# A change to a kernel

A Trainium2 kernel in raw Bass. Each change is traced through the code before it is run; then its result is given, and at the end why.

## The inputs

From the reference program:

~~~python
kernel_name = 'mk_conv_attn_hybrid_d2_conv_nchw128_r2_bd0cf8'
~~~

The reference program's inputs, by name, type and shape:

~~~text
x: float32 [16, 64, 56, 56]
L0_conv_w2: float32 [64, 64, 1, 3]
L0_conv_p6w: float32 [1, 64, 7, 1]
L0_conv_w7: float32 [64, 1, 1, 5]
L0_conv_w8: float32 [64, 1, 5, 5]
L0_conv_p9w: float32 [1, 1, 7, 64]
L1_attn_mask: bool [4, 2048]
L1_attn_wq_w: float32 [1024, 64]
L1_attn_wq_b: float32 [1024]
L1_attn_wk_w: float32 [1024, 64]
L1_attn_wk_b: float32 [1024]
L1_attn_wv_w: float32 [1024, 64]
L1_attn_wv_b: float32 [1024]
L1_attn_dense_w: float32 [64, 1024]
L1_attn_dense_b: float32 [64]
L1_ffn_gate_w: float32 [32, 64]
L1_ffn_gate_b: float32 [32]
L1_ffn_weight1: float32 [32, 65, 256]
L1_ffn_weight2: float32 [32, 257, 64]
~~~

## The kernel

This version passes the check below. Parts that the changes do not touch are left out, as marked.

~~~python
import math
import concourse.bass as bass
from concourse import mybir
from contextlib import ExitStack
F32, F16, BF16 = mybir.dt.float32, mybir.dt.float16, mybir.dt.bfloat16
ALU = mybir.AluOpType
ACT = mybir.ActivationFunctionType
AX = mybir.AxisListType
P = 128
IMAGES, C, H, W = 16, 64, 56, 56
S = H * W
PAIRS = IMAGES // 2
HEADS = 16
FEAT = HEADS * C
NCHUNK = FEAT // P
ROWS = 8
PIX = ROWS * W
NPIX = S // PIX
TILES = (S + P - 1) // P
LAST = S - (TILES - 1) * P
GROUP = 2 * PIX // P
GROUPS = [(g, min(GROUP, TILES - g)) for g in range(0, TILES, GROUP)]
NG = len(GROUPS)
SUB = PIX // 2
COLGROUP = 8
STEPS = 2 * NPIX
EXPERTS, HIDDEN = 32, 256
PADH, PITCH = H + 8, W + 6
GSIZE = 4 + PADH * PITCH + 8
PADH2, PADW2 = H + 6, W + 4
SPLIT = PITCH // 2
COLS = SPLIT + 6
HALFP = 2 * H
COLGROUPS = [(g, min(COLGROUP, COLS - g)) for g in range(0, COLS, COLGROUP)]
STRIP = 32
TURN = STRIP // 2
# ... lines 37 to 43 stand in the diff
SCALE_TILES = [None, None, 9, 10]
SPLIT_TILES = [None, None, 11, 12]
UTS_TILES = [None, 2, 13, 15]
DIAGONALS = 8
HALVES = (slice(0, C), slice(C, P))
CORR_SCALE = -1.0 / math.sqrt(S * 7 * C)
# ... lines 50 to 62 stand in the diff
CONV_PARTS += [((H - ROWS, H - ROWS // 2), ROWS // 2)]
def slot_of_step(j, lag):
    return j >= lag and (j - lag) % 4 == 0 and (j - lag) // 4 < STEPS
def tile_rows(t):
    return LAST if t == TILES - 1 else P
class Signal:
    def __init__(self, sem, per_pair, setup=0, unit=1):
        self.sem, self.per, self.setup, self.unit = sem, per_pair, setup, unit
    def first(self, n):
        return self.sem, n * self.unit
    def at(self, pair, n):
        return self.sem, pair * (self.per * self.unit) + (self.setup + n) * self.unit
    def after(self, n):
        return self.sem, (self.setup + PAIRS * self.per + n) * self.unit
def program(nc, x, w2, p6w, w7, w8, p9w, wq_w, wq_b, wk_w, wk_b, wv_w, wv_b, dense_w, dense_b,
# ... lines 78 to 80 left out
    with ctx:
# ... lines 82 to 84 left out
        def signal(name, per_pair=0, setup=0, unit=1):
            return Signal(ctx.enter_context(nc.semaphore(name)), per_pair, setup, unit)
        arena = sb("arena", [P, S + GSIZE + PADH2 * PADW2])
        X = arena[:, 0:S]
        G = arena[:, S:S + GSIZE]
        def g_window(row, col, rows):
            at = 4 + row * PITCH + col
            return G[:, at:at + rows * PITCH].rearrange("p (h w) -> p h w", w=PITCH)[:, :, 0:W]
        T2 = arena[:, S + GSIZE:].rearrange("p (h w) -> p h w", w=PADW2)
        QSIZE = NCHUNK * PIX
        region = sb("region", [P, COLS * P + 2 * S])
        Q = [region[:, i * QSIZE:(i + 1) * QSIZE].rearrange("p (c n) -> p c n", n=PIX) for i in range(3)]
        UCOL = region[:, 0:COLS * P].rearrange("p (j c) -> p j c", c=P)
        un1 = region[:, 0:TILES * P]
        E = region[:, QSIZE:QSIZE + 2 * FEAT].rearrange("p (b f) -> p b f", b=2)
# ... lines 100 to 104 left out
        Y = sb("Y", [P, S])
# ... lines 106 to 113 left out
        U2 = plane[:, :]
        small = sb("small", [P, S])
        MW = [small[:, i * FEAT:(1 + i) * FEAT].rearrange("p (c o) -> p c o", o=P) for i in range(2)]
        KK = [small[:, 2 * FEAT + i * NCHUNK * STRIP:2 * FEAT + (i + 1) * NCHUNK * STRIP]
# ... lines 118 to 123 stand in the diff
        D7 = sb("D7", [P, C])
        W2T = sb("W2T", [P, 3, P])
        P9T = sb("P9T", [P, 7, C])
        L10 = sb("L10", [P, 7, C])
# ... lines 128 to 137 left out
        DS = sb("DS", [P, PIX])
        OS = sb("OS", [P, 2, PIX])
# ... lines 140 to 143 left out
        W8C = sb("W8C", [P, 25])
# ... lines 145 to 149 left out
        BS = sb("BS", [P, NPIX, 6])
# ... lines 151 to 159 left out
        def front_uses(first=0):
            return [(("t2", n), misc()) for n in range(first, NPIX)]
        def back_uses(routing):
            uses = [(("ucol", g), misc()) for g in range(len(COLGROUPS))]
            uses += [("t3", "D")]
            uses += [(("wt", g), misc()) for g in range(2)] if routing else []
            uses += [("t3t", misc())] + ([("pool", "E")] if routing else [])
            for g in range(NG):
                uses += [(("conv", g), misc())]
                uses += [(("yt", g - 1), misc())] if g in (1, 2) else []
                uses += [(("uts", i, 0), misc()) for i in range(2)] if g == 2 else []
            return uses
        def pair_uses(last):
            uses = []
            for k in range(KTILES):
                uses += [(("kp", k), "AB"[k % 2])]
                uses += [(("yt", YT_TILES.index(k)), "C")] if k in YT_TILES else []
                uses += [(("kv", 0, 0), "C")] if k == 2 else []
                if k in UTS_TILES:
                    uses += [(("uts", i, UTS_TILES.index(k)), "DE"[i]) for i in range(2)]
                uses += [("gmean", "D")] if k == MEAN_TILE and not last else []
                uses += [("gvar", "E")] if k == VAR_TILE and not last else []
                uses += [(("kv", 1, 0), "D"), (("kv", 1, 1), "E")] if k == TILES else []
# ... lines 183 to 194 stand in the diff
            return uses + ([(("wt", g), misc()) for g in range(2)] + [("pool", "D")] if last
                           else back_uses(True))
        final_uses = [("hid", "A")] + [(("eo", g), "BC"[g % 2]) for g in range(2)]
        final_uses += [(("add", q, n), "ABC"[(q * NPIX + n) % 3]) for q in range(PAIRS) for n in range(NPIX)]
        spans = {
            "setup": [(k, misc()) for k in ("wk", "wq", "wd", "vd", "w2", "gw")]
            + [("gmean", misc()), ("gvar", misc())] + front_uses() + back_uses(False),
            "loop": pair_uses(False), "last": pair_uses(True), "final": final_uses}
        order, base = {}, {}
        count = dict.fromkeys("ABCDE", 0)
        for span, uses in spans.items():
            base[span] = dict(count)
            for key, a in uses:
                count[a] += 1
                order[span, key] = (a, count[a] - base[span][a])
            if span == "loop":
                per_pair = {a: count[a] - base[span][a] for a in "ABCDE"}
                count = {a: base[span][a] + (PAIRS - 1) * per_pair[a] for a in "ABCDE"}
# ... lines 213 to 215 left out
        class Here:
            def __init__(self, span, pair=0):
                self.span, self.pair = span, pair
            def value(self, a, n):
                if self.span == "loop":
                    return self.pair * per_pair[a] + (base["loop"][a] + n)
                return base[self.span][a] + n
            def area(self, key):
                return ps[order[self.span, key][0]]
            def room(self, key):
                a, n = order[self.span, key]
                return emptied_s[a].sem, self.value(a, n - 1 + spare[a])
            def filled(self, key):
                a, n = order[self.span, key]
                return filled_s[a].sem, self.value(a, n)
            def emptied(self, key):
                a, n = order[self.span, key]
                return emptied_s[a].sem, self.value(a, n + spare[a])
            def all_emptied(self, keys):
                return list({order[self.span, k][0]: self.emptied(k) for k in keys}.values())
            def all_before(self, which="ABC"):
                return [(emptied_s[a].sem, self.value(a, spare[a])) for a in which]
            def fill(self, key):
                return filled_s[order[self.span, key][0]].sem, 1
            def empty(self, key):
                return emptied_s[order[self.span, key][0]].sem, 1
# ... lines 242 to 245 left out
        def passed(eng):
            eng.sem_inc(waits_passed.sem, 1)
        loaded = signal("loaded", setup=1, unit=16 * 26)
        zeroed = signal("zeroed", setup=1)
        vstep = signal("vstep", per_pair=VLOOP, setup=VSETUP)
        prepared = signal("prepared", setup=4)
        x_loaded = signal("x_loaded", 1, unit=16)
# ... lines 253 to 258 stand in the diff
        ln2_sums = signal("ln2_sums", NG)
        ln2_std = signal("ln2_std", NG)
        un1_ready = signal("un1_ready", NG)
        un2_ready = signal("un2_ready", NG)
        u_high = signal("u_high", NG)
        u_split = signal("u_split", NG)
# ... lines 265 to 267 left out
        q_used = signal("q_used", 3 * STEPS)
        eq_ready = signal("eq_ready", 4 * STEPS)
        recip_ready = signal("recip_ready", STEPS)
        gstep = signal("gstep", 3 * STEPS)
        split_ready = signal("split_ready", STEPS)
# ... lines 273 to 277 left out
        w_stored = signal("w_stored", 1, setup=1, unit=16)
# ... lines 279 to 320 left out
        def _(sp):
# ... lines 322 to 338 left out
            sp.dma_start(X, x_v[0:P, :]).then_inc(x_loaded.sem, 16)
            sp.wait_ge(*zeroed.first(1))
# ... lines 341 to 344 left out
            def pair_of_images(here):
# ... lines 346 to 349 left out
                if here.span == "loop":
                    sp.dma_start(X, x_v[bass.ds((pair + 1) * P, P), :]).then_inc(x_loaded.sem, 16)
                else:
                    sp.dma_start(W1S, weight1.rearrange("e d h -> d e h")).then_inc(w1_loaded.sem, 16)
                sp.wait_ge(*here.emptied(("fold", NPIX - 1)))
# ... lines 355 to 362 left out
            end = Here("final")
            def last_load(k):
# ... lines 365 to 367 left out
                if k == BACK:
                    sp.wait_ge(*end.emptied("hid"))
# ... lines 370 to 378 left out
            sp.wait_ge(*Here("last").emptied("pool"))
# ... lines 380 to 391 left out
            for first, half in ((0, C), (2, 0), (4, C), (6, 0)):
                for i in range(2):
                    at, qs = half + i * EXPERTS, slice(first, first + 2)
                    sp.dma_start(OD[at:at + EXPERTS, qs, i * C:(i + 1) * C],
                                 o_v[i][:, qs]).then_inc(od_loaded.sem, 16)
            for k in range(PAIRS):
                b, n = last_buffer(k)
                q = LAST_ORDER[k]
                for w in end.all_emptied([("add", k, n) for n in range(NPIX)]):
                    sp.wait_ge(*w)
                sp.dma_start(out_v[q * P:(q + 1) * P, :], LT[b]).then_inc(last_out[b].sem, 16)
                if 2 <= k < PAIRS - BACK + 1:
                    last, turns = last_buffer(k - 1)
                    sp.wait_ge(*last_out[last].after(turns))
# ... lines 406 to 409 left out
        def _(pool):
# ... lines 411 to 422 left out
            pool.wait_ge(*loaded.first(1))
            def pair_of_images(here):
                pair = here.pair
                for k in range(KTILES):
                    i, t = divmod(k, TILES)
# ... lines 428 to 430 left out
                        pool.wait_ge(*products_done(k - 3, here))
                    r = tile_rows(t)
                    pool.tensor_tensor(
                        out=UA[0:r, k % 3], op=ALU.mult,
# ... lines 435 to 441 stand in the diff
                    passed(pool)
                    parts = RS3[:, s % 2]
                    pool.tensor_copy(parts, RR[:, 1]).then_inc(gstep.sem, 1)
                    pool.wait_ge(*gstep.at(pair, 3 * s + 1))
                    pool.tensor_tensor(out=RR[:, 2], in0=RR[:, 1], in1=parts,
                                       op=ALU.subtract).then_inc(gstep.sem, 1)
                    pool.wait_ge(*gstep.at(pair, 3 * s + 2))
                    passed(pool)
                    pool.tensor_copy(parts[32:64], RR[32:64, 2])
                    pool.tensor_copy(parts[64:96], RR[64:96, 2]).then_inc(gstep.sem, 1)
# ... lines 452 to 457 stand in the diff
            pool.wait_ge(*Here("last").emptied("pool"))
            pool.memset(OD, 0.0).then_inc(od_zeroed.sem, 1)
        @block.scalar
        def _(act):
            act.wait_ge(*zeroed.first(1))
            act.wait_ge(*loaded.first(1))
# ... lines 464 to 467 left out
            def front(here, chunks):
                for n in chunks:
                    key = ("t2", n)
                    act.wait_ge(*here.filled(key))
                    act.activation(T2[:, 3 + n * ROWS:3 + (n + 1) * ROWS, 2:2 + W],
                                   here.area(key)[:, 0:PIX].rearrange("p (h w) -> p h w", w=W),
                                   ACT.Copy).then_inc(*here.empty(key))
            def tokens(here, which, g):
                key, (t, m) = ({1: "yt", 2: "yt2"}[which], g), GROUPS[g]
                act.wait_ge(*here.filled(key))
                src = here.area(key)[:, 0:m * P].rearrange("p (t c) -> p t c", c=P)
                full = m if g < NG - 1 else m - 1
                ins = act.activation(UT[which][:, t:t + full, :], src[:, 0:full], ACT.Copy)
                if full < m:
                    ins = act.activation(UT[which][0:LAST, t + full, :], src[0:LAST, full], ACT.Copy)
                ins.then_inc(*here.empty(key))
            def deviations(sums, std, pair, g):
                act.wait_ge(*sums.at(pair, g + 1))
                act.activation(ST[:, g % 2, 2, :], ST[:, g % 2, 1, :], ACT.Sqrt, scale=1.0 / C,
                               bias=EPS[:, 0:1])\
                    .then_inc(std.sem, 1)
            def high_part(pair, g):
                t, m = GROUPS[g]
                act.wait_ge(*un1_ready.at(pair, g + 1))
                act.activation(UHL[:, 2 * t:2 * t + 2 * m, 0, :], UN[1][:, 2 * t:2 * t + 2 * m, :], ACT.Copy)\
                    .then_inc(u_high.sem, 1)
            def split_tokens(here, g):
                for i in range(2):
# ... lines 496 to 498 left out
                    act.activation(UTS[i][:, t * P:t * P + n], here.area(key)[:, 0:512].bitcast(F16)[:, 0:n],
                                   ACT.Copy).then_inc(*here.empty(key))
            def routing_weights(here):
                for g in range(2):
# ... lines 503 to 506 left out
                    ins = act.activation(WT[:, 16 * g:16 * g + full, :], src[:, 0:full], ACT.Copy)
                    if full < m:
                        ins = act.activation(WT[0:LAST, 16 * g + full, :], src[0:LAST, full], ACT.Copy)
                    ins.then_inc(*here.empty(key))
            def back(here, pair, routing):
                for g, (j, m) in enumerate(COLGROUPS):
                    key = ("ucol", g)
                    act.wait_ge(*here.filled(key))
                    act.activation(UCOL[0:HALFP, j:j + m, :],
                                   here.area(key)[0:HALFP, 0:m * P].rearrange("p (j c) -> p j c", c=P),
                                   ACT.Copy).then_inc(*here.empty(key))
# ... lines 518 to 524 left out
                    deviations(ln1_sums, ln1_std, pair, g)
                    high_part(pair, g)
            def shares(here):
                act.wait_ge(*lmax_ready.at(here.pair, 1))
                act.activation(EW, LG, ACT.Exp, bias=MX[:, 8:9], accum_out=MX[:, 9:10])\
# ... lines 530 to 535 stand in the diff
                    wide = FEAT // (1 + i)
                    act.wait_ge(*here.filled(key))
                    act.activation(AT[i][:, b * wide:(b + 1) * wide], here.area(key)[:, 0:wide], ACT.Copy)\
                        .then_inc(*here.empty(key))
            def pair_of_images(here):
                pair = here.pair
                for k in range(KTILES):
                    r = tile_rows(k % TILES)
                    act.wait_ge(*here.filled(("kp", k)))
                    act.activation(E[0:r, k % 2], here.area(("kp", k))[0:r, :], ACT.Exp,
# ... lines 546 to 555 left out
                    if k == VAR_TILE and here.span == "loop":
# ... lines 557 to 559 left out
                products_out(here, 1)
                for j in range(ALL_SLOTS):
                    if j < SLOTS:
                        key = ("qp", *divmod(j, 4))
                        act.wait_ge(*here.filled(key))
# ... lines 565 to 570 stand in the diff
                        deviations(ln2_sums, ln2_std, pair, LN2_SLOTS[j - 5])
                    if here.span == "loop" and j in FRONT_SLOTS:
                        front(here, [FRONT_SLOTS[j]])
                deviations(ln2_sums, ln2_std, pair, NG - 1)
                for g, (t, m) in enumerate(GROUPS):
                    key, n = ("u2", g), min(S - t * P, m * P)
                    act.wait_ge(*here.filled(key))
                    act.activation(U2[:, t * P:t * P + n], here.area(key)[:, 0:n], ACT.Copy)\
                        .then_inc(*here.empty(key))
                for n in range(NPIX):
                    key = ("lg", n)
                    act.wait_ge(*here.filled(key))
                    act.activation(LG[:, n * PIX:(n + 1) * PIX], here.area(key)[0:C, 0:PIX], ACT.Identity,
                                   bias=GBC[:, 0:1]).then_inc(*here.empty(key))
                if here.span == "loop":
# ... lines 586 to 589 left out
            start = Here("setup")
            act.wait_ge(*zeroed.first(2))
            group_norm(start)
            front(start, range(NPIX))
            back(start, 0, False)
            with act.Fori(0, PAIRS - 1) as pair:
                pair_of_images(Here("loop", pair))
            pair_of_images(Here("last", PAIRS - 1))
            end = Here("final")
            act.wait_ge(*end.filled("hid"))
            act.activation(HID, end.area("hid")[:, :].rearrange("p (a e b) -> p a e b", a=2, b=IMAGES),
                           ACT.Gelu).then_inc(*end.empty("hid"))
        @block.vector
        def _(dve):
            links = [0]
            now = [vstep.first]
# ... lines 606 to 611 left out
            dve.wait_ge(*zeroed.first(1))
            dve.wait_ge(*loaded.first(1))
# ... lines 614 to 633 left out
            for m in range(3):
                rows = slice(32 * m, 32 * m + 32)
                for j in range(2):
# ... lines 637 to 639 left out
                    link(dve.tensor_tensor(out=SEL[:, j, m, j, :].rearrange("p (g c h) -> p g c h", g=2, h=2),
                                           in0=rows_of_heads[:, 0, 0:2], in1=rows_of_heads[:, 1, 0:2],
                                           op=ALU.add))
            turns = IDN[:, :].rearrange("p (j a r) -> p j a r", a=2, r=TURN)
            link(dve.tensor_tensor(out=FOLD[:, :].rearrange("p (j r) -> p j r", r=TURN),
                                   in0=turns[:, :, 0], in1=turns[:, :, 1], op=ALU.add))
            link(dve.tensor_copy(BD[:, :, P], IDN[:, C - 1:C].broadcast_to([P, HEADS])))
            link(dve.tensor_copy(BD[:, :, P + 1], IDN[:, P - 1:P].broadcast_to([P, HEADS])))
            start = Here("setup")
# ... lines 649 to 669 left out
            dve.wait_ge(*zeroed.first(2))
            def group_norm(pair, n):
                if n == 0:
                    dve.wait_ge(*x_loaded.at(pair, 1))
                dve.bn_stats(out=BS[:, n, :], in_=X[:, n * PIX:(n + 1) * PIX]).then_inc(stats.sem, 1)
                if n == NPIX - 1:
                    dve.wait_ge(*stats.at(pair, NPIX))
                    passed(dve)
                    dve.bn_aggr(out=MV[:, 0:2], in_=BS[:, :, :]).then_inc(gn_mean.sem, 1)
            def group_norm_variance(here):
# ... lines 680 to 683 left out
                dve.tensor_tensor(out=MV[:, 5:6], in0=MV[:, 4:5], in1=MV[:, 1:2], op=ALU.add)\
                    .then_inc(*here.empty("gmean"))
            def group_norm_apply(here):
                dve.wait_ge(*here.emptied("gvar"))
                link(dve.reciprocal(MV[:, 7:8], MV[:, 6:7]))
# ... lines 689 to 707 stand in the diff
                        window, w = T2[:, row + 3:row + rows + 3, k:k + W], W7C
                        if k == 0:
                            for at in here.all_emptied([("t2", n) for n in range(2 * g, min(2 * g + 2, NPIX))]):
                                dve.wait_ge(*at)
                    chunk = X[:, row * W:(row + rows) * W].rearrange("p (h w) -> p h w", w=W)
                    dve.scalar_tensor_tensor(out=chunk, in0=window, scalar=w[:, k:k + 1], in1=chunk,
                                             op0=ALU.mult, op1=ALU.add).then_inc(taps_done.sem, 1)
                piece[0] = end
            def taps(here):
# ... lines 717 to 724 left out
                dve.tensor_tensor(out=L10[:, 3, :], in0=L10[:, 3, :], in1=D7[:, :], op=ALU.add)\
# ... lines 726 to 733 left out
            def conv_residual(here, pair, g):
                key, (parts, rows) = ("conv", g), CONV_PARTS[g]
                dve.wait_ge(*here.filled(key))
                if g == 0:
                    dve.wait_ge(*(taps_done.first(FIRST_PIECES) if here.span == "setup"
                                  else taps_done.at(pair, PIECES)))
                for b, row in enumerate(parts):
                    cut = slice(row * W, (row + rows) * W)
                    for i in range(2):
                        ins = dve.tensor_tensor(
                            out=Y[HALVES[i], cut], in0=here.area(key)[HALVES[i ^ b], i * 512:i * 512 + rows * W],
                            in1=X[HALVES[i], cut], op=ALU.add)
                ins.then_inc(*here.empty(key))
            def norm_part(here, which, sums, g, part):
                t, m = GROUPS[g]
                u = UN[which][:, 2 * t:2 * t + 2 * m, :]
                st = ST[:, g % 2, :, 0:2 * m]
                if part == 0:
                    dve.wait_ge(*here.emptied(({1: "yt", 2: "yt2"}[which], g)))
                    link(dve.tensor_reduce(out=st[:, 0], in_=u, axis=AX.X, op=ALU.add))
                    link(dve.tensor_scalar(st[:, 3], st[:, 0], 1.0 / C, None, ALU.mult))
                elif part == 1:
                    link(dve.tensor_tensor(out=u, in0=u, in1=st[:, 3].unsqueeze(2).broadcast_to([P, 2 * m, C]),
                                           op=ALU.subtract))
                elif part == 2:
                    link(dve.tensor_tensor(out=SQ[:, 0:2 * m, :], in0=u, in1=u, op=ALU.mult))
                else:
                    dve.tensor_reduce(out=st[:, 1], in_=SQ[:, 0:2 * m, :], axis=AX.X, op=ALU.add)\
                        .then_inc(sums.sem, 1)
            def norm_sums(here, which, sums, g):
                for part in range(4):
                    norm_part(here, which, sums, g, part)
            def norm_scale(which, std, pair, g):
                t, m = GROUPS[g]
                u = UN[which][:, 2 * t:2 * t + 2 * m, :]
# ... lines 769 to 780 left out
                dve.tensor_tensor(out=UHL[:, 2 * t:2 * t + 2 * m, 1, :], op=ALU.subtract,
                                  in0=UN[1][:, 2 * t:2 * t + 2 * m, :],
                                  in1=UHL[:, 2 * t:2 * t + 2 * m, 0, :]).then_inc(u_split.sem, 1)
            def routing(here):
# ... lines 785 to 790 stand in the diff
                    .then_inc(l2_ready.sem, 1)
            def shares(here):
                dve.wait_ge(*exp_ready.at(here.pair, 2))
                link(dve.tensor_tensor(out=EW, in0=EW, in1=L2, op=ALU.subtract))
# ... lines 795 to 803 left out
            def back(here, pair, before):
                if before is not None:
                    routing(here)
                    depthwise(here, pair, 7)
                    shares(here)
                if before is not None:
                    depthwise(here, pair, PIECES)
                else:
                    depthwise(here, pair, 51)
                taps(here)
                if before is None:
                    depthwise(here, pair, PIECES)
# ... lines 816 to 818 left out
                for g in range(NG):
# ... lines 820 to 824 left out
            def k_features(here, k):
# ... lines 826 to 831 left out
                dve.scalar_tensor_tensor(out=KT[0:r, k % 3], in0=E[0:r, k % 2], scalar=1.0,
# ... lines 833 to 846 left out
            def q_features(here, s, cc):
                n, key = 4 * s + cc, ("qp", s, cc)
                dve.wait_ge(*eq_ready.at(here.pair, n + 1))
                if s >= 3:
                    dve.wait_ge(*(here.filled(("out", s - 3)) if cc == 3
                                  else q_used.at(here.pair, 3 * (s - 3) + cc + 1)))
                dve.scalar_tensor_tensor(
                    out=Q[s % 3][:, 2 * cc:2 * cc + 2, :], in0=EQ[:, cc % 2], scalar=1.0,
                    in1=here.area(key)[:, :].rearrange("p (c n) -> p c n", c=2)[:, :, 0:PIX],
                    op0=ALU.min, op1=ALU.max).then_inc(*here.empty(key))
            def q_scale(here, s, cc):
                key = ("rb", s, cc)
                q = Q[s % 3][:, 2 * cc:2 * cc + 2, :]
                dve.wait_ge(*here.filled(key))
                dve.tensor_tensor(out=q, in0=q, op=ALU.mult,
                                  in1=here.area(key)[:, :].rearrange("p (c n) -> p c n", c=2)[:, :, 0:PIX])\
                    .then_inc(*here.empty(key))
            def den_parts(here, s):
                n = s // 2
                dve.wait_ge(*here.filled(("den", s)))
                dve.tensor_tensor(out=DS[:, :], in0=here.area(("den", s))[:, 0:PIX],
                                  in1=CST[:, n * PIX:(n + 1) * PIX], op=ALU.mult)\
                    .then_inc(*here.empty(("den", s)))
            def den_guard(here, s):
                dve.wait_ge(*here.filled(("dsum", s)))
                dve.tensor_scalar(RR[:, 0], here.area(("dsum", s))[0:96, 0:SUB], DEN_EPS, None, ALU.add)\
                    .then_inc(*here.empty(("dsum", s)))
            def den_reciprocal(here, s):
                dve.wait_ge(*here.emptied(("dsum", s)))
                if s >= 1:
                    dve.wait_ge(*split_ready.at(here.pair, s))
                dve.reciprocal(RR[:, 1], RR[:, 0]).then_inc(recip_ready.sem, 1)
            def out_parts(here, s):
                n = s // 2
                dve.wait_ge(*here.filled(("out", s)))
                dve.tensor_tensor(out=OS[:, s % 2], in0=here.area(("out", s))[:, 0:PIX],
                                  in1=CST[:, n * PIX:(n + 1) * PIX], op=ALU.mult)\
                    .then_inc(*here.empty(("out", s)))
            def out_residual(here, n):
                cut = slice(n * PIX, (n + 1) * PIX)
                dve.wait_ge(*here.filled(("fold", n)))
                dve.scalar_tensor_tensor(out=Y[:, cut], in0=here.area(("fold", n))[:, 0:PIX],
                                         scalar=DBC[:, 0:1], in1=Y[:, cut], op0=ALU.add, op1=ALU.add)\
                    .then_inc(*here.empty(("fold", n)))
            def pair_of_images(here):
                pair = here.pair
                conv = here.span == "loop"
                for k in range(KTILES):
# ... lines 895 to 902 left out
                    if conv and STATS_TILE <= k < STATS_TILE + NPIX:
# ... lines 904 to 906 left out
                    if conv and k == NORM_TILE:
                        group_norm_apply(here)
                    if conv and k > NORM_TILE:
                        depthwise(here, pair + 1, K_PIECES)
# ... lines 911 to 936 stand in the diff
                    depthwise(here, pair + 1, FRONT_PIECES)
                if here.span == "loop":
                    back(here, pair + 1, pair)
                else:
# ... lines 941 to 943 left out
            for n in range(NPIX):
# ... lines 945 to 949 left out
            with dve.Fori(0, PAIRS - 1) as pair:
                links[0] = piece[0] = 0
                now[0] = lambda n: vstep.at(pair, n)
                pair_of_images(Here("loop", pair))
# ... lines 954 to 956 left out
            pair_of_images(Here("last", PAIRS - 1))
            end = Here("final")
            dve.memset(ONES, 1.0).then_inc(ones_ready.sem, 1)
            for g in range(2):
                dve.wait_ge(*end.filled(("eo", g)))
                dve.tensor_copy(EO[:, 16 * g:16 * g + 16, :],
                                end.area(("eo", g))[0:IMAGES, :].rearrange("p (e o) -> p e o", o=C))\
                    .then_inc(*end.empty(("eo", g)))
            for k in range(PAIRS):
# ... lines 966 to 968 left out
                for n in range(NPIX):
                    key, cut = ("add", k, n), slice(n * PIX, (n + 1) * PIX)
                    dve.wait_ge(*end.filled(key))
                    dve.tensor_tensor(out=LT[b][:, cut], in0=end.area(key)[:, 0:PIX], in1=LT[b][:, cut],
                                      op=ALU.add).then_inc(*end.empty(key))
        @block.tensor
        def _(pe):
            pe.wait_ge(*zeroed.first(1))
            pe.wait_ge(*loaded.first(1))
            start = Here("setup")
            for m, (n, w) in enumerate((("wk", "k"), ("wq", "q"))):
                pe.wait_ge(*prepared.first(m + 1))
# ... lines 981 to 987 left out
            pe.wait_ge(*prepared.first(4))
            pe.wait_ge(*start.emptied("wd"))
# ... lines 990 to 1004 left out
            pe.wait_ge(*start.emptied("gw"))
            def group_norm(here, pair, key):
                pe.wait_ge(*(gn_mean.at(pair, 1) if key == "gmean" else here.emptied("gmean")))
# ... lines 1008 to 1011 left out
            def front(here, pair, chunks):
                for n in chunks:
                    if n == 0:
                        pe.wait_ge(*g_ready.at(pair, 1))
                    key = ("t2", n)
                    pe.wait_ge(*here.room(key))
                    for k in range(3):
                        ins = pe.matmul(here.area(key)[:, 0:PIX], W2T[:, k, :],
                                        g_window(4 + n * ROWS, k - 1, ROWS), start=k == 0, stop=k == 2)
# ... lines 1021 to 1038 left out
            def turned_correlations(here):
                pe.wait_ge(*here.emptied("t3"))
                pe.wait_ge(*here.room("t3t"))
                passed(pe)
# ... lines 1043 to 1047 left out
            def conv(here, g):
                key, (parts, rows) = ("conv", g), CONV_PARTS[g]
                pe.wait_ge(*here.room(key))
                passed(pe)
                first = here.span == "setup"
                def quarters(weights, window, start, stop):
                    for b, row in enumerate(parts):
                        for i in range(2):
                            ins = pe.matmul(here.area(key)[HALVES[i ^ b], i * 512:i * 512 + rows * W],
                                            weights[HALVES[i]], window(row)[HALVES[i]], start=start, stop=stop)
                    return ins
                for j in range(DIAGONALS if first else 0):
                    k = 25 - DIAGONALS + j
                    quarters(DIAG[:, j, :], lambda row: g_window(row + 2 * (k // 5), 2 * (k % 5) - 4, rows),
# ... lines 1062 to 1067 stand in the diff
                for k in range(7):
                    ins = quarters(L10[:, k, :], lambda row: T2[:, row + k:row + k + rows, 2:2 + W],
                                   k == 0 and not first, k == 6)
                ins.then_inc(*here.fill(key))
            def to_tokens(here, which, g):
                key, (t, m) = ({1: "yt", 2: "yt2"}[which], g), GROUPS[g]
                pe.wait_ge(*here.room(key))
                passed(pe)
# ... lines 1076 to 1079 left out
            def split_tokens(here, pair, g):
                pe.wait_ge(*u_split.at(pair, g + 1))
                for i in range(2):
                    key, (t, m) = ("uts", i, g), GROUPS[g]
                    pe.wait_ge(*here.room(key))
                    passed(pe)
# ... lines 1086 to 1091 left out
            def routing_weights(here):
                pe.wait_ge(*w_ready.at(here.pair, 1))
                for g in range(2):
                    key = ("wt", g)
                    pe.wait_ge(*here.room(key))
                    passed(pe)
# ... lines 1098 to 1127 left out
            def k_project(here, k):
# ... lines 1129 to 1134 left out
                for n in range(2):
                    cut = slice(n * 512, (n + 1) * 512)
# ... lines 1137 to 1140 left out
            def k_products(here, k):
# ... lines 1142 to 1146 left out
                pe.wait_ge(*here.emptied(("kp", k)))
# ... lines 1148 to 1158 left out
            def head_matrices(here, i):
                for b in range(1 + i):
                    pe.wait_ge(*here.emptied(("kv", i, b)))
# ... lines 1162 to 1180 left out
            def q_denominators(here, s, g):
                key, i = ("den", s), s % 2
                if g == 0:
                    pe.wait_ge(*here.room(key))
                    if s < 2:
                        for w in here.all_emptied([("m", i, 0), ("m", i, 1)]):
                            pe.wait_ge(*w)
                        passed(pe)
                for w in here.all_emptied([("qp", s, 2 * g), ("qp", s, 2 * g + 1)]):
                    pe.wait_ge(*w)
                for j in range(STRIPS):
                    c = STRIPS * g + j
                    ins = pe.matmul(here.area(key)[j * STRIP:(j + 1) * STRIP, 0:PIX], KK[i][:, c, :],
                                    Q[s % 3][:, c, :], start=g == 0, stop=g == 1)
                if g == 1:
                    ins.then_inc(*here.fill(key))
            def q_sums(here, s):
                key = ("dsum", s)
                pe.wait_ge(*here.emptied(("den", s)))
# ... lines 1200 to 1205 left out
            def q_broadcast(here, s, cc):
                key = ("rb", s, cc)
                pe.wait_ge(*split_ready.at(here.pair, s + 1))
                pe.wait_ge(*here.room(key))
                for a in range(2):
                    c = 2 * cc + a
                    for j in range(2):
                        at = a * 512 + j * SUB
                        ins = pe.matmul(here.area(key)[:, at:at + SUB],
                                        SELB[:, j, 2 * c:2 * c + 2, :].rearrange("p h c -> p (h c)"),
                                        RS3[:, s % 2], start=True, stop=True)
                ins.then_inc(*here.fill(key))
            def q_output(here, s, cc):
# ... lines 1219 to 1221 left out
                pe.wait_ge(*here.emptied(("rb", s, cc)))
                for c in (2 * cc, 2 * cc + 1):
                    ins = pe.matmul(here.area(key)[:, 0:PIX], MW[i][:, c, :], Q[s % 3][:, c, :],
# ... lines 1225 to 1229 left out
            def q_fold(here, n):
                key = ("fold", n)
                pe.wait_ge(*here.emptied(("out", 2 * n + 1)))
                pe.wait_ge(*here.room(key))
                for i in range(2):
                    ins = pe.matmul(here.area(key)[i * C:(i + 1) * C, 0:PIX], FOLD[:, :], OS[:, i],
                                    start=True, stop=True)
                ins.then_inc(*here.fill(key))
            def pair_of_images(here):
# ... lines 1239 to 1241 left out
                for k in range(KTILES + 2):
# ... lines 1243 to 1250 left out
                    if here.span == "loop" and k == MEAN_TILE:
                        group_norm(here, pair + 1, "gmean")
                    if here.span == "loop" and k == VAR_TILE:
                        group_norm(here, pair + 1, "gvar")
# ... lines 1255 to 1281 stand in the diff
                    pe.wait_ge(*here.room(key))
                    passed(pe)
                    for a in range(m):
                        r = tile_rows(t + a)
# ... lines 1286 to 1288 left out
                for w in here.all_emptied([("u2", g) for g in range(NG)]):
                    pe.wait_ge(*w)
                for n in range(NPIX):
                    key = ("lg", n)
                    pe.wait_ge(*here.room(key))
                    pe.matmul(here.area(key)[0:C, 0:PIX], GWT[:, :], U2[:, n * PIX:(n + 1) * PIX],
                              start=True, stop=True).then_inc(*here.fill(key))
                if here.span == "loop":
# ... lines 1297 to 1302 left out
            front(start, 0, range(NPIX))
            back(start, 0, False)
            with pe.Fori(0, PAIRS - 1) as pair:
                pair_of_images(Here("loop", pair))
            pair_of_images(Here("last", PAIRS - 1))
            end = Here("final")
            pe.wait_ge(*w1_loaded.after(1))
            pe.wait_ge(*end.room("hid"))
            pe.wait_ge(*Here("last").emptied("pool"))
            for e in range(EXPERTS):
                for a in range(2):
                    col = (a * EXPERTS + e) * IMAGES
                    ins = pe.matmul(end.area("hid")[:, col:col + IMAGES], W1S[:, e, a * P:(a + 1) * P],
                                    PT[:, e, :], start=True, stop=True)
            ins.then_inc(*end.fill("hid"))
            pe.wait_ge(*end.emptied("hid"))
            pe.wait_ge(*ones_ready.after(1))
            pe.wait_ge(*w2_loaded.after(1))
            for g in range(2):
                key = ("eo", g)
                pe.wait_ge(*end.room(key))
                for e in range(16 * g, 16 * g + 16):
                    dst = end.area(key)[0:IMAGES, e % 16 * C:(e % 16 + 1) * C]
# ... lines 1326 to 1328 left out
                ins.then_inc(*end.fill(key))
            pe.wait_ge(*od_loaded.after(1))
            for k in range(PAIRS):
# ... lines 1332 to 1335 left out
                for n in range(NPIX):
                    key = ("add", k, n)
                    pe.wait_ge(*end.room(key))
                    pe.matmul(end.area(key)[:, 0:PIX], OD[:, LAST_ORDER[k], :],
                              LFULL[b][:, n * PIX:(n + 1) * PIX], start=True, stop=True)\
                        .then_inc(*end.fill(key))
# ... lines 1342 to 1379 left out
~~~

## The check

Each version is built for the chip and then run in the instruction-level simulator with its race detector on. The run must end, and the outputs must be finite and agree with the reference within bounds. A version can fail by a data race, a semaphore race, a deadlock, NaN or inf, wrong values, a read of memory that it has not written, or a refusal by the build. The simulator fills memory that was never written with NaN and refuses most reads of bytes that still belong to an earlier tile.

## Change 1, to the kernel above

~~~diff
--- before.py
+++ after.py
@@ -37,7 +37,10 @@
 STRIPS = P // STRIP
 KTILES = 2 * TILES
 TAPS = [(8, k) for k in range(25)] + [(7, k) for k in (0, 1, 3, 4)]
-PIECES = len(TAPS) * NG
+POOL_UNITS = 2
+POOL_PIECES = 25 * POOL_UNITS
+DVE_PIECES = 25 * (NG - POOL_UNITS)
+PIECES = DVE_PIECES + (len(TAPS) - 25) * NG
 YT_TILES = [None, None, 0, 1]
 SUM_TILES = [None, None, 0, 4]
 STD_TILE = 8
@@ -50,13 +53,14 @@
 FIRST_TAPS = TAPS[:25 - DIAGONALS] + TAPS[25:]
 FIRST_PIECES = len(FIRST_TAPS) * NG
 STATS_TILE, MEAN_TILE, CENTRE_TILE, VAR_TILE, NORM_TILE = 3, 12, 13, 15, 16
-K_PIECES, FRONT_PIECES, Q_PIECES, DRAIN_PIECES = 1, 8, (1, 0, 1, 1), 2
+K_PIECES, FRONT_PIECES, Q_PIECES, DRAIN_PIECES = 1, PIECES, (1, 0, 0, 1), 1
+PRODUCT_SLOT, POOL_LAG = 3, 4
 SLOTS = 4 * STEPS
-DEN_LAG, SUM_LAG, RB_LAG, OUT_LAG, PARTS_LAG, FOLD_LAG = 4, 5, 8, 9, 13, 18
+DEN_LAG, SUM_LAG, RECIP_LAG, RB_LAG, OUT_LAG, PARTS_LAG, FOLD_LAG = 4, 5, 6, 8, 9, 13, 18
 FOLD_SLOTS = {8 * n + FOLD_LAG: n for n in range(NPIX)}
-FRONT_SLOTS = {SLOTS + 2 + n: n for n in range(NPIX)}
-LN2_SLOTS = {28: 0, 44: 1, 60: 2, 68: 3}
-ALL_SLOTS = 69
+FRONT_SLOTS = {SLOTS + 1 + n: n for n in range(NPIX)}
+LN2_SLOTS = {27: 0, 43: 1, 59: 2, 67: 3}
+ALL_SLOTS = 68
 BACK = 4
 LN_EPS, GN_EPS, DEN_EPS = 1e-5, 1e-5, 1e-5
 CONV_PARTS = [((2 * g * ROWS, (2 * g + 1) * ROWS), ROWS) for g in range(NG - 1)]
@@ -118,6 +122,7 @@
               .rearrange("p (c m) -> p c m", m=STRIP) for i in range(2)]
         uhl = UHL[:, :, :, :].rearrange("p g s c -> p (g s c)")
         L2 = uhl.bitcast(F32)[0:C, 0:S]
+        PRODUCT = [uhl.bitcast(F32)[:, i * 2 * PIX:(i + 1) * 2 * PIX] for i in range(3)]
         EQ = sb("EQ", [P, 2, 2, PIX])
         WKH, WKL, WQH, WQL = (sb(n, [P, FEAT], F16) for n in ("WKH", "WKL", "WQH", "WQL"))
         BD = sb("BD", [P, HEADS, P + 2])
@@ -183,12 +188,12 @@
             uses += [(("m", i, g), misc()) for i in range(2) for g in range(2)]
             for j in range(ALL_SLOTS):
                 uses += [(("qp", *divmod(j, 4)), "AB"[j % 2])] if j < SLOTS else []
-                uses += [(("fold", FOLD_SLOTS[j]), "C")] if j in FOLD_SLOTS else []
-                uses += [(("yt2", LN2_SLOTS[j]), "C")] if j in LN2_SLOTS else []
+                uses += [(("fold", FOLD_SLOTS[j]), "E")] if j in FOLD_SLOTS else []
+                uses += [(("yt2", LN2_SLOTS[j]), "A")] if j in LN2_SLOTS else []
                 uses += [(("rb", *divmod(j - RB_LAG, 4)), "C")] if 0 <= j - RB_LAG < SLOTS else []
                 uses += [(("dsum", (j - SUM_LAG) // 4), "E")] if slot_of_step(j, SUM_LAG) else []
                 uses += [(("den", (j - 2) // 4), "E")] if slot_of_step(j, 2) else []
-                uses += [(("t2", FRONT_SLOTS[j]), "E")] if j in FRONT_SLOTS and not last else []
+                uses += [(("t2", FRONT_SLOTS[j]), "AB"[j % 2])] if j in FRONT_SLOTS and not last else []
                 uses += [(("out", (j - OUT_LAG) // 4), "D")] if slot_of_step(j, OUT_LAG) else []
             uses += [(("u2", g), misc()) for g in range(NG)]
             uses += [(("lg", n), misc()) for n in range(NPIX)]
@@ -253,6 +258,8 @@
         stats = signal("stats", NPIX)
         gn_mean = signal("gn_mean", 1)
         g_ready = signal("g_ready", 1)
+        product_ready = signal("product_ready", POOL_PIECES, setup=-POOL_PIECES)
+        pool_taps = signal("pool_taps", POOL_PIECES, setup=-POOL_PIECES)
         taps_done = signal("taps_done", PIECES, setup=FIRST_PIECES - PIECES)
         ln1_sums = signal("ln1_sums", NG)
         ln1_std = signal("ln1_std", NG)
@@ -435,7 +442,15 @@
                         in0=UN[1][0:r, 2 * t + i:2 * t + i + 1, :].broadcast_to([r, 2, C]),
                         in1=CS[0:r, t, :].unsqueeze(2).broadcast_to([r, 2, C]),
                     ).then_inc(ua_ready.sem, 1)
-                for s in range(STEPS):
+                def tap_sum(m):
+                    cut = slice(m % POOL_UNITS * 2 * PIX, (m % POOL_UNITS + 1) * 2 * PIX)
+                    if m >= POOL_UNITS:
+                        pool.wait_ge(*pool_taps.at(pair + 1, m - POOL_UNITS + 1))
+                        passed(pool)
+                    pool.wait_ge(*product_ready.at(pair + 1, m + 1))
+                    pool.tensor_tensor(out=X[:, cut], in0=X[:, cut], in1=PRODUCT[m % 3],
+                                       op=ALU.add).then_inc(pool_taps.sem, 1)
+                def split(s):
                     pool.wait_ge(*recip_ready.at(pair, s + 1))
                     if s >= 2:
                         pool.wait_ge(*here.filled(("rb", s - 2, 3)))
@@ -452,6 +467,13 @@
                     pool.wait_ge(*gstep.at(pair, 3 * s + 3))
                     pool.tensor_tensor(out=parts[64:96], in0=RR[64:96, 2], in1=parts[64:96],
                                        op=ALU.subtract).then_inc(split_ready.sem, 1)
+                    pool.wait_ge(*split_ready.at(pair, s + 1))
+                    passed(pool)
+                for j in range(SLOTS + POOL_LAG):
+                    if slot_of_step(j, RECIP_LAG + 1):
+                        split((j - RECIP_LAG - 1) // 4)
+                    if here.span == "loop" and POOL_LAG <= j < POOL_LAG + POOL_PIECES:
+                        tap_sum(j - POOL_LAG)
             with pool.Fori(0, PAIRS - 1) as pair:
                 pair_of_images(Here("loop", pair))
             pair_of_images(Here("last", PAIRS - 1))
@@ -530,6 +552,15 @@
                     .then_inc(exp_ready.sem, 1)
                 act.wait_ge(*l2_ready.at(here.pair, 1))
                 act.activation(L2, L2, ACT.Exp, bias=MX[:, 8:9]).then_inc(exp_ready.sem, 1)
+            def tap_product(here, pair, m):
+                g, k = m % POOL_UNITS, m // POOL_UNITS
+                if m == 0:
+                    act.wait_ge(*g_ready.at(pair, 1))
+                if m >= 3:
+                    act.wait_ge(*pool_taps.at(pair, m - 2))
+                act.activation(PRODUCT[m % 3].rearrange("p (h w) -> p h w", w=W),
+                               g_window(2 * g * ROWS + 2 * (k // 5), 2 * (k % 5) - 4, 2 * ROWS),
+                               ACT.Copy, scale=W8C[:, k:k + 1]).then_inc(product_ready.sem, 1)
             def products_out(here, i):
                 for b in range(1 + i):
                     key = ("kv", i, b)
@@ -565,6 +596,8 @@
                         act.activation(EQ[:, j % 2], here.area(key)[:, :]
                                        .rearrange("p (c n) -> p c n", c=2)[:, :, 0:PIX],
                                        ACT.Exp, bias=NEG1[:, 0:1]).then_inc(eq_ready.sem, 1)
+                    if here.span == "loop" and PRODUCT_SLOT <= j < PRODUCT_SLOT + POOL_PIECES:
+                        tap_product(here, pair + 1, j - PRODUCT_SLOT)
                     if j in LN2_SLOTS:
                         tokens(here, 2, LN2_SLOTS[j])
                     if j - 5 in LN2_SLOTS:
@@ -689,19 +722,28 @@
                 dve.tensor_scalar(g_window(4, 0, H), X.rearrange("p (h w) -> p h w", w=W),
                                   MV[:, 2:3], MV[:, 7:8], ALU.subtract, ALU.mult).then_inc(g_ready.sem, 1)
             piece = [0]
-            def depthwise(here, pair, count):
+            def depthwise(here, pair, count, limit=PIECES):
                 first = here.span == "setup"
-                taps = FIRST_TAPS if first else TAPS
-                end = min(piece[0] + count, len(taps) * NG)
+                end = min(piece[0] + count, FIRST_PIECES if first else limit)
                 for m in range(piece[0], end):
-                    (which, k), g = taps[m // NG], m % NG
+                    if first:
+                        (which, k), g = FIRST_TAPS[m // NG], m % NG
+                        if m >= NG:
+                            dve.wait_ge(*taps_done.first(m - NG + 1))
+                    elif m < DVE_PIECES:
+                        which, k, g = 8, m // (NG - POOL_UNITS), POOL_UNITS + m % (NG - POOL_UNITS)
+                        if m >= NG - POOL_UNITS:
+                            dve.wait_ge(*taps_done.at(pair, m - (NG - POOL_UNITS) + 1))
+                    else:
+                        (which, k), g = TAPS[25 + (m - DVE_PIECES) // NG], (m - DVE_PIECES) % NG
+                        if m == DVE_PIECES:
+                            dve.wait_ge(*pool_taps.at(pair, POOL_PIECES))
+                        if m >= DVE_PIECES + NG or g >= POOL_UNITS:
+                            dve.wait_ge(*taps_done.at(pair, m - NG + 1))
+                    if m == 0:
+                        dve.wait_ge(*g_ready.at(pair, 1))
                     row = 2 * g * ROWS
                     rows = min(2 * ROWS, H - row)
-                    if m >= NG:
-                        dve.wait_ge(*(taps_done.first(m - NG + 1) if first
-                                      else taps_done.at(pair, m - NG + 1)))
-                    elif m == 0:
-                        dve.wait_ge(*g_ready.at(pair, 1))
                     if which == 8:
                         window, w = g_window(row + 2 * (k // 5), 2 * (k % 5) - 4, rows), W8C
                     else:
@@ -785,6 +827,9 @@
                 for w in here.all_emptied([("lg", n) for n in range(NPIX)]):
                     dve.wait_ge(*w)
                 passed(dve)
+                if here.span == "loop":
+                    dve.wait_ge(*pool_taps.at(here.pair + 1, POOL_PIECES))
+                    passed(dve)
                 link(dve.max(out=MX[:, 0:8], in_=LG))
                 dve.tensor_scalar(MX[:, 8:9], MX[:, 0:1], -1.0, None, ALU.mult).then_inc(lmax_ready.sem, 1)
                 dve.match_replace(out=L2, in_to_replace=MX[:, 0:8], in_values=LG, imm_value=LOW)\
@@ -911,26 +956,28 @@
                 for i in range(2):
                     head_matrices(here, i)
                 for j in range(ALL_SLOTS):
+                    if 1 <= j <= SLOTS:
+                        q_features(here, *divmod(j - 1, 4))
                     if slot_of_step(j, PARTS_LAG):
                         out_parts(here, (j - PARTS_LAG) // 4)
+                    if 0 <= j - RB_LAG < SLOTS:
+                        q_scale(here, *divmod(j - RB_LAG, 4))
                     if j in FOLD_SLOTS:
                         out_residual(here, FOLD_SLOTS[j])
-                    if 0 <= j - RB_LAG < SLOTS:
-                        q_scale(here, *divmod(j - RB_LAG, 4))
-                    if j < SLOTS:
-                        q_features(here, *divmod(j, 4))
                     if slot_of_step(j, DEN_LAG):
                         den_parts(here, (j - DEN_LAG) // 4)
                     if slot_of_step(j, SUM_LAG):
                         den_guard(here, (j - SUM_LAG) // 4)
-                        den_reciprocal(here, (j - SUM_LAG) // 4)
+                    if slot_of_step(j, RECIP_LAG):
+                        den_reciprocal(here, (j - RECIP_LAG) // 4)
                     for part in range(4):
                         if j - 1 - part in LN2_SLOTS:
                             norm_part(here, 2, ln2_sums, LN2_SLOTS[j - 1 - part], part)
                     if j - 6 in LN2_SLOTS:
                         norm_scale(2, ln2_std, pair, LN2_SLOTS[j - 6]).then_inc(un2_ready.sem, 1)
                     if conv:
-                        depthwise(here, pair + 1, Q_PIECES[j % 4] if j < SLOTS else DRAIN_PIECES)
+                        depthwise(here, pair + 1, Q_PIECES[j % 4], DVE_PIECES) if j < SLOTS + POOL_LAG else \
+                            depthwise(here, pair + 1, DRAIN_PIECES)
                 norm_sums(here, 2, ln2_sums, NG - 1)
                 norm_scale(2, ln2_std, pair, NG - 1).then_inc(un2_ready.sem, 1)
                 if conv:
@@ -1062,6 +1109,7 @@
                              j == 0, False)
                 if g == 0:
                     pe.wait_ge(*here.emptied("t3t"))
+                    passed(pe)
                     for w in here.all_emptied([("t2", m) for m in range(NPIX)]):
                         pe.wait_ge(*w)
                     passed(pe)
@@ -1255,27 +1303,25 @@
                 for i in range(2):
                     head_matrices(here, i)
                 for j in range(ALL_SLOTS):
-                    scaled, late = 0 <= j - RB_LAG < SLOTS, j in FOLD_SLOTS or j in LN2_SLOTS
                     if j < SLOTS:
                         q_project(here, *divmod(j, 4))
+                    if 0 <= j - RB_LAG < SLOTS:
+                        q_broadcast(here, *divmod(j - RB_LAG, 4))
                     if j in FOLD_SLOTS:
                         q_fold(here, FOLD_SLOTS[j])
                     if j in LN2_SLOTS:
+                        pe.wait_ge(*here.emptied(("fold", min(2 * LN2_SLOTS[j] + 1, NPIX - 1))))
                         to_tokens(here, 2, LN2_SLOTS[j])
-                    if scaled and not late:
-                        q_broadcast(here, *divmod(j - RB_LAG, 4))
                     if slot_of_step(j, SUM_LAG):
                         q_sums(here, (j - SUM_LAG) // 4)
-                    if slot_of_step(j, 2):
-                        q_denominators(here, (j - 2) // 4, 0)
                     if slot_of_step(j, DEN_LAG):
                         q_denominators(here, (j - DEN_LAG) // 4, 1)
                     if here.span == "loop" and j in FRONT_SLOTS:
                         front(here, pair + 1, [FRONT_SLOTS[j]])
                     if 0 <= j - OUT_LAG < SLOTS:
                         q_output(here, *divmod(j - OUT_LAG, 4))
-                    if scaled and late:
-                        q_broadcast(here, *divmod(j - RB_LAG, 4))
+                    if slot_of_step(j, 2):
+                        q_denominators(here, (j - 2) // 4, 0)
                 for g, (t, m) in enumerate(GROUPS):
                     key = ("u2", g)
                     pe.wait_ge(*un2_ready.at(pair, g + 1))
~~~

### Trace

1. Hunks in order.
   - Constants: 50 Pool pieces, DVE_PIECES 50, PIECES 66; new lags; FRONT_SLOTS 57..63; LN2_SLOTS 27, 43, 59, 67; ALL_SLOTS 68.
   - `PRODUCT`: three fp32 views on UHL.
   - PSUM areas: fold moves C to E, yt2 C to A, t2 E to A/B.
   - Two new semaphores, `product_ready` and `pool_taps`.
   - Pool: `tap_sum` and `split` interleaved.
   - ACT: `tap_product` from G into PRODUCT.
   - DVE: `depthwise` split by unit; `routing` waits on `pool_taps`; slot order changed, with `q_features` one slot later and `den_reciprocal` one slot later.
   - PE: `passed` in conv; slot order changed; fold wait before `to_tokens`.

2. Sizes. PIX=448 and NG=4. The three products cover 3·896 = 2688 fp32. `L2` already takes 3136 fp32 of the same view, so the slices are inside. Nothing is allocated. PIECES = 50+16 = 66, FIRST_PIECES = 21·4 = 84.

3. Semaphore offsets. `taps_done` has setup 84-66 = 18, so `at(1, n)` is 66+18+n = 84+n, which matches 84 setup increments. `product_ready.at(1, 1)` is 50-50+1 = 1, and `at(7, 50)` is 350. Both new counters start at pair 1, the first one the loop produces.

4. Does PRODUCT overwrite UHL while it is read? The last uts transposes are at k=15, and ACT waits on their fills in `split_tokens` before slot 3. The DVE low half precedes those fills through `u_split`. At the other end `match_replace(out=L2` follows the wait on `pool_taps.at(here.pair + 1, POOL_PIECES)`. The next `high_part` comes after that. Other aliases, if any, are in lines left out.

5. PRODUCT rotation. For m=3, ACT waits `pool_taps.at(pair, 1)`, so sum 0 has read buffer 0. For m=49 it waits for 47, sum 46, and 46%3 = 49%3 = 1. Pool waits for product m+1 in each turn. The window `g_window(2 * g * ROWS + 2 * (k // 5), ...)` with g 0 or 1 covers rows 0..31, and cut is 0:896 or 896:1792, which agree. The ACT operands are SBUF, with a [P,1] scale. The Trainium skill lists scale as an immediate or a per-partition pointer, and W8C is loaded before `loaded`, on which ACT has waited.

6. X on Pool and DVE. Before piece 50 the DVE touches only g = 2 + m%2, X from 1792 on. Pool repeats a half at m-2 and waits on its own `pool_taps` for that. Piece 50 (g 0) waits for all 50 Pool sums. Piece 51 follows it. Piece 52 (g 2) waits for 49 pieces, i.e. piece 48, tap 24 of g 2. Piece 53 waits for 50, piece 49. Piece 54 waits for 51, piece 50. All chains are closed. `conv_residual` waits for 66 pieces, which imply Pool's. The first Pool write follows `g_ready` through ACT, so the normalising read of X is over.

7. Does G get overwritten under ACT's reads? The next `group_norm_apply` is on the DVE after its wait on 50 `pool_taps`, and each of these followed its `product_ready`. Ordered through Pool.

8. Piece budget. k=17..49 gives 33; slots 0..59 add two in four, capped at 50; slots 60..67 take 50..57; `FRONT_PIECES`=66 finishes. Piece 50 at slot 60 needs t2 0,1 (slots 57, 58); 51 at slot 61 needs 2,3 (59, 60); 52 at slot 62 needs 4,5 (61, 62); 53 at slot 63 needs 6 (63). None needs a later slot.

9. Area order against issue order. Slot 18: the list gives E to fold, then den; PE issues `q_fold`, then `q_denominators(…, 0)` last. Slot 17 has dsum 3 before them. Den s opens at 4s+2, closes at 4s+4, dsum at 4s+5. Nothing enters E between, since folds sit at j%4==2. Slot 27: A goes qp 26, yt2, qp 28. Slots 57..60: B t2 0; A t2 1; yt2 A and t2 2 B; A t2 3. PE keeps that order.

10. Can A's emptied counter be met by the wrong increment, now that ACT and DVE both raise it in the slot loop? PE fills yt2 only after room, i.e. qp 26 emptied by the DVE, and fills qp 28 only after yt2 is emptied by ACT. The increments are serial.

11. Deadlock at slot 18. PE: broadcast 10 needs split 2, Pool slot 15. Pool has passed tap 10, which needs ACT slot 13, and needs reciprocal 2 at DVE slot 14. PE then folds, having `out` 1 emptied at DVE slot 17. Den 4 needs `out_residual` at DVE slot 18, preceded there by `q_features`(17) and `q_scale`(10); the broadcast for it was issued before the fold. No cycle.

12. Deadlock at slot 27. `to_tokens` waits for fold 1 (DVE slot 26) and room in A, qp 26, the first item of DVE slot 27, needing only ACT slot 26. ACT empties yt2 after product 24, which waits for sum 21 at Pool slot 25. Slots 43, 59 and 67 wait for folds 3, 5, 6 of slots 42, 58, 66; group g covers exactly folds 2g and 2g+1.

13. Late `q_features`. Den half 0 at slot 4s+2 needs features 4s and 4s+1, DVE slots 4s+1 and 4s+2, the latter first in its slot. Half 1 at 4s+4 needs DVE slot 4s+4's first item. qp j needs j-2 emptied, DVE slot j-1. EQ reuse follows the same room chain, also across yt2. Feature 55 runs at slot 56, within `1 <= j <= SLOTS`.

14. Reciprocal one slot later. RR[:,0] from guard s (4s+5) is read at 4s+6 and rewritten at 4s+9. The wait on dsum emptied is kept, and a fold emptied in E in between only raises the count. RR[:,1] waits for split s-1, Pool slot 4s+3. The last split, s=13, is at 59, inside range(60).

15. OS reuse. `out_parts(2n+2)` waits for a fill at PE slot 8n+20, after fold n at 8n+18; the Trainium skill says matmuls complete in program order. Out s opens at 4s+9 after `out_parts(s-1)` in that DVE slot, filled at PE slot 4s+8. D is free.

16. Values. The same 25 taps are applied per unit, as product then add in fp32, so at most rounding differs. In setup `depthwise` keeps the old taps, count and waits, with `g_ready` still at m=0.

17. No fault follows from the printed lines. The riskiest new access is the PRODUCT write over UHL and its later reuse as L2, closed by the uts fills on ACT's side and by the `pool_taps` wait in `routing`. Some doubt stays for aliases in omitted lines. The forecast is a pass.

Verdict before the run: it passes the check (chance of passing: 80 in 100).

### Result

The version passed the check. It also gave the right result on a Trainium2 chip.

## Why change 1 passed

A near version failed with a data race:

~~~text
RaceCondition: Single-core race (core 0)
READ(Y) without proper synchronization with prior op WRITE(Y) which is DVE instruction #535, but this READ is only synchronized with DVE instructions through #534.
[cut]
~~~

From that version to this one:

~~~diff
--- before.py
+++ after.py
@@ -194,5 +194,5 @@
                 uses += [(("dsum", (j - SUM_LAG) // 4), "E")] if slot_of_step(j, SUM_LAG) else []
                 uses += [(("den", (j - 2) // 4), "E")] if slot_of_step(j, 2) else []
-                uses += [(("t2", FRONT_SLOTS[j]), "BA"[j % 2])] if j in FRONT_SLOTS and not last else []
+                uses += [(("t2", FRONT_SLOTS[j]), "AB"[j % 2])] if j in FRONT_SLOTS and not last else []
                 uses += [(("out", (j - OUT_LAG) // 4), "D")] if slot_of_step(j, OUT_LAG) else []
             uses += [(("u2", g), misc()) for g in range(NG)]
@@ -1110,4 +1110,5 @@
                 if g == 0:
                     pe.wait_ge(*here.emptied("t3t"))
+                    passed(pe)
                     for w in here.all_emptied([("t2", m) for m in range(NPIX)]):
                         pe.wait_ge(*w)
@@ -1310,4 +1311,5 @@
                         q_fold(here, FOLD_SLOTS[j])
                     if j in LN2_SLOTS:
+                        pe.wait_ge(*here.emptied(("fold", min(2 * LN2_SLOTS[j] + 1, NPIX - 1))))
                         to_tokens(here, 2, LN2_SLOTS[j])
                     if slot_of_step(j, SUM_LAG):
~~~

The place most likely to break is `to_tokens(here, 2, ...)` reading Y on the PE. Before the change, fold and yt2 both used area C, so the room wait for yt2 also covered the DVE's `out_residual`. The change puts fold in E and yt2 in A.

At slots 27 and 43 the wait for room in A is met by `q_features`, which the DVE issues after the fold's Y write. At slots 59 and 67 no such later DVE instruction meets it. In the loop, the tile last in A is a t2, which ACT empties. In the last pair it is qp 54 at slot 59, emptied by `q_features` in DVE slot 55, and the previous yt2 at slot 67. None of these says anything about fold 5 (slot 58) or fold 6 (slot 66). `pe.wait_ge(*here.emptied(("fold", min(2 * LN2_SLOTS[j] + 1, NPIX - 1))))` supplies the order.

The near version lacks this line, and its message reports a READ(Y) synchronized through DVE #534 while the write is #535. Of the differing lines, only this one orders a Y read. Likely the pair is slot 59's transposes and fold 5, whose write directly follows `q_scale` in DVE slot 58; the message names neither a slot nor a pair. The rule, a wait that covers the writer's completion, comes from the code and the message. The near version on a chip: not run.

The trace in hindsight. Step 12 holds the deciding line, but reads it as a deadlock question and never says that room in A fails to order Y. Step 17 calls the PRODUCT write the riskiest access; the near run shows Y.

False steps:
- Step 12, "needing only ACT slot 26": `q_features` 26 also waits for `q_used` 12.
- Step 12, "group g covers exactly folds 2g and 2g+1": group 3 has fold 6 alone.
- Step 5, the window "covers rows 0..31": those are output rows; over all taps the windows reach G rows 0..39.

Step 4 rests on left-out call sites of `split_tokens`. The pass settles its alias doubt for the simulator, and the chip run gave the right result.

To carry over. When a change moves a PSUM tile to another area, list what the old area's room wait ordered besides the bank, here the DVE write of Y before the PE's transposes, and find the wait that now orders it at each slot, the last ones included.
